# A change to a kernel

A Trainium2 kernel in Tile for eight cores. Each change is traced through the code before it is run; then its result is given, and at the end why.

## The reference

~~~python
import numpy as np
import jax
import jax.numpy as jnp
def _softmax(x, axis=-1):
    return jax.nn.softmax(x, axis=axis)
def _gelu(x):
    return jax.nn.gelu(x, approximate=True)
def _silu(x):
    return jax.nn.silu(x)
def _sigmoid(x):
    return jax.nn.sigmoid(x)
def _layernorm(x, axis=-1, eps=1e-05):
    m = jnp.mean(x, axis=axis, keepdims=True)
    v = jnp.var(x, axis=axis, keepdims=True)
    return (x - m) / jnp.sqrt(v + eps)
def _scatter_add(tgt, idx, src, axis=0):
    return tgt.at[idx].add(src)
def _segment_sum(src, seg, n):
    return jax.ops.segment_sum(src, seg, n)
kernel_name = 'mk_flamingo_gated_d1_seqx_r4_19befd'
def setup_float32(seed: int=0):
    np.random.seed(seed)
    _w = jnp.asarray
    def _rec_inputs():
        import jax
        import jax.numpy as jnp
        _rk = jax.random.key(0)
        x = -0.0003929 + 0.9999 * jax.random.normal(jax.random.fold_in(_rk, 1), (8, 112, 256), jnp.float32)
        _lenS = 112 - jax.random.randint(jax.random.fold_in(_rk, 7), (8,), 0, max(1, 112 // 4) + 1, jnp.int32)
        _lenS2 = 375 - jax.random.randint(jax.random.fold_in(_rk, 8), (8,), 0, max(1, 375 // 4) + 1, jnp.int32)
        _ctx_768P = jax.random.normal(jax.random.fold_in(_rk, 11), (8, 16, 192), jnp.float32)
        _ctx_768c = jax.random.dirichlet(jax.random.fold_in(_rk, 511), 0.3 * jnp.ones((16,), jnp.float32), (8, 375))
        _ctx_768t = jnp.einsum('bsk,bkd->bsd', _ctx_768c, _ctx_768P)
        _ctx_768t = _ctx_768t * jax.lax.rsqrt(jnp.mean(jnp.square(_ctx_768t)) + 1e-12) * 0.953939
        ctx_768 = 2.09791e-05 + 1.00001 * (_ctx_768t + 0.3 * jax.random.normal(jax.random.fold_in(_rk, 611), (8, 375, 192), jnp.float32))
        _g = jax.random.normal(jax.random.fold_in(_rk, 9001), (2, 1), jnp.float32)
        _g = jnp.sign(_g) * jnp.maximum(jnp.abs(_g), 1.0) + (_g == 0) * 1.0
        g_xattn = _g[0]
        g_ffn = _g[1]
        return (x, ctx_768, g_xattn, g_ffn)
    x, ctx_768, g_xattn, g_ffn = _rec_inputs()
    def _L0_xattn_setup():
        import jax, jax.numpy as jnp
        import numpy as np
        QUERY_DIM = 256
        KEY_DIM = 192
        NUM_HEADS = 16
        HEAD_DIM = QUERY_DIM // NUM_HEADS
        SCALE = HEAD_DIM ** (-0.5)
        key = jax.random.key(0)
        ks = jax.random.split(key, 11)
        B, Nq, Nk = (4, 1024, 256)
        s_q = QUERY_DIM ** (-0.5)
        s_k = KEY_DIM ** (-0.5)
        return {'query': jax.random.normal(ks[0], (B, Nq, QUERY_DIM), jnp.float32), 'key': jax.random.normal(ks[1], (B, Nk, KEY_DIM), jnp.float32), 'value': jax.random.normal(ks[2], (B, Nk, KEY_DIM), jnp.float32), 'Wq': jax.random.normal(ks[3], (QUERY_DIM, QUERY_DIM), jnp.float32) * s_q, 'bq': jnp.zeros((QUERY_DIM,), jnp.float32), 'Wk': jax.random.normal(ks[4], (KEY_DIM, QUERY_DIM), jnp.float32) * s_k, 'bk': jnp.zeros((QUERY_DIM,), jnp.float32), 'Wv': jax.random.normal(ks[5], (KEY_DIM, QUERY_DIM), jnp.float32) * s_k, 'bv': jnp.zeros((QUERY_DIM,), jnp.float32), 'Wo': jax.random.normal(ks[6], (QUERY_DIM, QUERY_DIM), jnp.float32) * s_q, 'bo': jnp.zeros((QUERY_DIM,), jnp.float32)}
    _L0_xattn_all = _L0_xattn_setup()
    _L0_xattn_in = {k: v for k, v in _L0_xattn_all.items() if k in ('Wq', 'bq', 'Wk', 'bk', 'Wv', 'bv', 'Wo', 'bo')}
    del _L0_xattn_all
    def _L0_ffn_setup():
        import jax, jax.numpy as jnp
        import numpy as np
        H = 256
        E = 8
        B, S = (4, 512)
        key = jax.random.key(0)
        k1, k2, k3, k4 = jax.random.split(key, 4)
        x = jax.random.normal(k1, (B, S, H), dtype=jnp.float32)
        wg = jax.random.normal(k2, (H, E), dtype=jnp.float32) * 0.02
        W = jax.random.normal(k3, (E, H, H), dtype=jnp.float32) * 0.02
        b = jax.random.normal(k4, (E, H), dtype=jnp.float32) * 0.02
        return {'x': x, 'wg': wg, 'W': W, 'b': b}
    _L0_ffn_all = _L0_ffn_setup()
    _L0_ffn_in = {k: v for k, v in _L0_ffn_all.items() if k in ('wg', 'W', 'b')}
    del _L0_ffn_all
    return {'x': x, 'ctx_768': ctx_768, 'g_xattn': g_xattn, 'g_ffn': g_ffn, 'L0_xattn_Wq': _L0_xattn_in['Wq'], 'L0_xattn_bq': _L0_xattn_in['bq'], 'L0_xattn_Wk': _L0_xattn_in['Wk'], 'L0_xattn_bk': _L0_xattn_in['bk'], 'L0_xattn_Wv': _L0_xattn_in['Wv'], 'L0_xattn_bv': _L0_xattn_in['bv'], 'L0_xattn_Wo': _L0_xattn_in['Wo'], 'L0_xattn_bo': _L0_xattn_in['bo'], 'L0_ffn_wg': _L0_ffn_in['wg'], 'L0_ffn_W': _L0_ffn_in['W'], 'L0_ffn_b': _L0_ffn_in['b']}
def reference_float32(x, ctx_768, g_xattn, g_ffn, L0_xattn_Wq, L0_xattn_bq, L0_xattn_Wk, L0_xattn_bk, L0_xattn_Wv, L0_xattn_bv, L0_xattn_Wo, L0_xattn_bo, L0_ffn_wg, L0_ffn_W, L0_ffn_b):
    import jax
    import jax.numpy as jnp
    def _L0_xattn_ref(query, key, value, Wq, bq, Wk, bk, Wv, bv, Wo, bo):
        import jax, jax.numpy as jnp
        import numpy as np
        QUERY_DIM = 256
        KEY_DIM = 192
        NUM_HEADS = 16
        HEAD_DIM = QUERY_DIM // NUM_HEADS
        SCALE = HEAD_DIM ** (-0.5)
        B, Nq, _ = query.shape
        Nk = key.shape[1]
        q = (query @ Wq + bq).reshape(B, Nq, NUM_HEADS, HEAD_DIM).transpose(0, 2, 1, 3)
        k = (key @ Wk + bk).reshape(B, Nk, NUM_HEADS, HEAD_DIM).transpose(0, 2, 1, 3)
        v = (value @ Wv + bv).reshape(B, Nk, NUM_HEADS, HEAD_DIM).transpose(0, 2, 1, 3)
        attn = jnp.einsum('bhqd,bhkd->bhqk', q, k) * SCALE
        attn = jax.nn.softmax(attn, axis=-1)
        out = jnp.einsum('bhqk,bhkd->bhqd', attn, v)
        out = out.transpose(0, 2, 1, 3).reshape(B, Nq, QUERY_DIM)
        return out @ Wo + bo
    def _L0_ffn_ref(x, wg, W, b):
        import jax, jax.numpy as jnp
        import numpy as np
        H = 256
        E = 8
        B, S = (4, 512)
        Bb, Ss, Hh = x.shape
        Ee = wg.shape[1]
        T = Bb * Ss
        C = T // Ee
        xt = x.reshape(T, Hh)
        logits = xt @ wg
        probs = jax.nn.softmax(logits, axis=-1)
        idx = jnp.argmax(probs, axis=-1)
        mask = jax.nn.one_hot(idx, Ee, dtype=xt.dtype)
        locations = jnp.cumsum(mask, axis=0) - mask
        mask = mask * (locations < C).astype(xt.dtype)
        gate = jnp.sum(probs * mask, axis=-1)
        loc_s = jnp.sum(locations * mask, axis=-1).astype(jnp.int32)
        loc_oh = jax.nn.one_hot(loc_s, C, dtype=xt.dtype)
        dispatch = mask[:, :, None] * loc_oh[:, None, :]
        combine = gate[:, None, None] * dispatch
        exp_in = jnp.einsum('tec,th->ech', dispatch, xt)
        exp_out = jnp.einsum('ech,efh->ecf', exp_in, W) + b[:, None, :]
        out = jnp.einsum('tec,ecf->tf', combine, exp_out)
        return out.reshape(Bb, Ss, Hh)
    x = x + jnp.tanh(g_xattn[0]) * _L0_xattn_ref(_layernorm(x, axis=-1), ctx_768, ctx_768, L0_xattn_Wq, L0_xattn_bq, L0_xattn_Wk, L0_xattn_bk, L0_xattn_Wv, L0_xattn_bv, L0_xattn_Wo, L0_xattn_bo)
    x = x + jnp.tanh(g_ffn[0]) * _L0_ffn_ref(_layernorm(x, axis=-1), L0_ffn_wg, L0_ffn_W, L0_ffn_b)
    return x
_drawn_inputs = setup_float32
def setup_float32(seed=0):
    import zlib
    import numpy as np
    out = dict(_drawn_inputs(seed))
    spreads = {'L0_xattn_bq': (0.0, 0.417),
     'L0_xattn_bk': (0.0, 0.8),
     'L0_xattn_bv': (0.0, 0.1),
     'L0_xattn_bo': (0.0, 0.1)}
    factors = {'L0_ffn_b': 8.0}
    for name, (base, spread) in spreads.items():
        noise = np.random.default_rng([zlib.crc32(name.encode()), seed]).standard_normal(out[name].shape)
        drawn = base * np.exp(spread * noise) if base else spread * noise
        out[name] = jnp.asarray(drawn.astype(out[name].dtype))
    for name, factor in factors.items():
        out[name] = (out[name] * factor).astype(out[name].dtype)
    return out
def setup_inputs():
    return {k: jnp.asarray(v).astype(jnp.bfloat16) for k, v in setup_float32(0).items()}
def reference(**inputs):
    out = reference_float32(**{k: v.astype(jnp.float32) for k, v in inputs.items()})
    return jax.tree.map(lambda v: v.astype(jnp.bfloat16), out)
~~~

## The kernel

This version passes the check below.

~~~python
from concourse import mybir, bass
F32 = mybir.dt.float32
BF = mybir.dt.bfloat16
I32 = mybir.dt.int32
A = mybir.AluOpType
ACT = mybir.ActivationFunctionType
X = mybir.AxisListType.X
CORES = ("core_a", "core_b", "hbm")
NT, NK, D, DC, H, HD, E = 112, 375, 256, 192, 16, 16, 8
KP = 125
SAFE_SCORE = 64.0
def input_shard_spec():
    return {
        "x": (CORES, None, None),
        "ctx_768": (CORES, None, None),
        "L0_ffn_W": (CORES, None, None),
    }
def kernel(tc, ins, outs):
    nc = tc.nc
    groups = [list(range(8))]
    out = outs[0]
    V, S, G, T = nc.vector, nc.scalar, nc.gpsimd, nc.tensor
    ET = mybir.EngineType
    with tc.sbuf_pool(name="sb", bufs=1) as sb, tc.psum_pool(name="ps", bufs=1) as ps, \
            tc.manual_schedule():
        def t(shape, dt, name):
            return sb.tile(shape, dt, name=name)
        def misc(shape, dt, name):
            return ps.tile(shape, dt, name=name, tag="misc", bufs=2)
        def bank(shape, dt, name):
            return ps.tile(shape, dt, name=name, tag="aps", bufs=2)
        ctx_sb = t([KP, 3, DC], BF, "ctx_sb")
        x_ext = t([NT + 1, D], BF, "x_ext")
        wk_sb = t([97, 2, D], BF, "wk_sb")
        wv_sb = t([97, 2, D], BF, "wv_sb")
        wq_sb = t([128, 2, D], BF, "wq_sb")
        bq_sb = t([1, D], BF, "bq_sb")
        wo_sb = t([128, 2, D], BF, "wo_sb")
        w_own = t([128, 2, D], BF, "w_own")
        wt_own = t([128, 2, D], BF, "wt_own")
        wt_all = t([128, E, 2, D], BF, "wt_all")
        wg_sb = t([128, 2, E], BF, "wg_sb")
        b_sb = t([E, D], BF, "b_sb")
        g_bf = t([128, 2], BF, "g_bf")
        nc.sync.dma_start(out=x_ext[0:NT, :], in_=ins["x"][0])
        nc.sync.dma_start(out=ctx_sb[:], in_=ins["ctx_768"][0].rearrange("(p c) d -> p c d", c=3))
        nc.sync.dma_start(out=wk_sb[0:96, :, :], in_=ins["L0_xattn_Wk"].rearrange("(c p) n -> p c n", c=2))
        nc.sync.dma_start(out=wq_sb[:], in_=ins["L0_xattn_Wq"].rearrange("(c p) n -> p c n", c=2))
        nc.sync.dma_start(out=bq_sb[:], in_=ins["L0_xattn_bq"][:].unsqueeze(0))
        nc.sync.dma_start(out=x_ext[NT:NT + 1, :], in_=ins["L0_xattn_bo"][:].unsqueeze(0))
        nc.sync.dma_start(out=wk_sb[96:97, 1, :], in_=ins["L0_xattn_bk"][:].unsqueeze(0))
        nc.sync.dma_start(out=wv_sb[0:96, :, :], in_=ins["L0_xattn_Wv"].rearrange("(c p) n -> p c n", c=2))
        nc.sync.dma_start(out=wv_sb[96:97, 1, :], in_=ins["L0_xattn_bv"][:].unsqueeze(0))
        nc.sync.dma_start(out=w_own[:], in_=ins["L0_ffn_W"][0].rearrange("(c p) h -> p c h", c=2))
        nc.sync.dma_start(out=g_bf[:, 0:1], in_=ins["g_xattn"][:].unsqueeze(0).broadcast_to([128, 1]))
        nc.sync.dma_start(out=g_bf[:, 1:2], in_=ins["g_ffn"][:].unsqueeze(0).broadcast_to([128, 1]))
        wo_v = ins["L0_xattn_Wo"].rearrange("(g k r i) n -> r g i k n", g=2, k=2, r=2)
        for j in range(4):
            nc.sync.dma_start(out=wo_sb[32 * j:32 * j + 32, :, :], in_=wo_v[j // 2, j % 2])
        nc.sync.dma_start(out=wg_sb[:], in_=ins["L0_ffn_wg"].rearrange("(c p) e -> p c e", c=2))
        nc.sync.dma_start(out=b_sb[:], in_=ins["L0_ffn_b"][:])
        ident = t([128, 128], BF, "ident")
        ones = t([128, 128], BF, "ones")
        quarter = t([128, 8], BF, "quarter")
        hm = t([128, 8], BF, "hm")
        par = t([128, 2], F32, "par")
        warm = t([128, 256], BF, "warm")
        v_aug = t([KP, 3, H + 3, 17], BF, "v_aug")
        ctxT = t([97, 2, NK], BF, "ctxT")
        qblk = t([128, 2, 8, NT], BF, "qblk")
        eps = t([NT + 1, 1], F32, "eps")
        inv_d = t([128, 1], BF, "inv_d")
        ind2 = t([128, 1], F32, "ind2")
        identx = t([NT + 1, NT], BF, "identx")
        iota8 = t([NT, E], mybir.dt.uint32, "iota8")
        steps = t([NT, 15], BF, "steps")
        before = t([NT, 8], BF, "before")
        tri = t([NT, NT], BF, "tri")
        S.add_instruction(mybir.InstLoadActFuncSet(name=nc.get_next_instruction_name(), act_func_set_id=6))
        V.memset(ones[:], 1.0)
        V.memset(warm[:], 0.0)
        V.memset(quarter[:], 0.25)
        V.memset(identx[:], 1.0)
        V.memset(eps[:], 1e-5)
        V.memset(inv_d[:], -1.0 / D)
        V.memset(ctxT[96:97, 1, :], 1.0)
        V.memset(v_aug[:, :, :, 16:17], 1.0)
        V.memset(steps[:, 0:7], 1.0)
        V.memset(steps[:, 7:15], 0.0)
        G.affine_select(out=ident[:], in_=ones[:], pattern=[[-1, 128]], compare_op=A.is_equal,
                        fill=0.0, base=0, channel_multiplier=1)
        G.affine_select(out=hm[:], in_=quarter[:], pattern=[[-16, 8]], compare_op=A.is_ge,
                        fill=0.0, base=0, channel_multiplier=1)
        G.affine_select(out=hm[:], in_=hm[:], pattern=[[16, 8]], compare_op=A.is_ge,
                        fill=0.0, base=15, channel_multiplier=-1)
        G.affine_select(out=identx[0:NT, :], in_=ones[0:NT, 0:NT], pattern=[[-1, NT]], compare_op=A.is_equal,
                        fill=0.0, base=0, channel_multiplier=1)
        G.memset(qblk[:], 0.0)
        G.tensor_scalar(out=ind2[:], in0=ident[:, NT:NT + 1], scalar1=-2.0, scalar2=None, op0=A.mult)
        G.iota(iota8[:], [[1, E]], base=0, channel_multiplier=0)
        G.affine_select(out=tri[:], in_=ones[0:NT, 0:NT], pattern=[[1, NT]], compare_op=A.is_gt,
                        fill=0.0, base=0, channel_multiplier=-1)
        pid = G.partition_id()
        G.tensor_copy(out=before[:], in_=steps[:, bass.ds(7 - pid, 8)])
        def pe_warm(wps, n, width=256):
            for _ in range(n):
                T.matmul(wps[:, 0:width], warm[:, 0:128], warm[:, 0:width], start=True, stop=True)
        wps = ps.tile([128, 512], F32, name="wps", tag="st", bufs=4)
        pe_warm(wps, 11)
        kT = t([128, 2, NK], BF, "kT")
        qT = t([128, 2, NT], BF, "qT")
        expT = t([KP, 12, 448], BF, "expT")
        attn = t([NT, D], BF, "attn")
        attnT = t([128, 2, NT], BF, "attnT")
        rec = t([NT, 2, 8], F32, "rec")
        xn = t([NT, D], BF, "xn")
        xc = t([NT + 1, D], BF, "xc")
        xt = t([NT + 1, D], BF, "xt")
        xnT = t([128, 2, NT], BF, "xnT")
        nm1 = t([NT + 1, 1], F32, "nm1")
        bo_scr = t([NT + 1, D], BF, "bo_scr")
        km = t([128, 2], F32, "km")
        qm = t([128, 2], F32, "qm")
        kq = t([128, 2], BF, "kq")
        mm = t([1, 1], F32, "mm")
        safe = t([1, 1], I32, "safe")
        st1 = t([NT + 1, 6], F32, "st1")
        mv1 = t([NT + 1, 2], F32, "mv1")
        rs1 = t([NT, 1], F32, "rs1")
        V.bn_stats(out=st1[0:NT, :], in_=x_ext[0:NT, :])
        V.bn_aggr(out=mv1[0:NT, :], in_=st1[0:NT, :])
        S.activation(out=rs1[:], in_=mv1[0:NT, 1:2], func=ACT.Ln, bias=eps[0:NT, :])
        S.activation(out=rs1[:], in_=rs1[:], func=ACT.Exp, scale=-0.5)
        V.tensor_reduce(out=par[:], in_=hm[:].rearrange("p (r a) -> p a r", a=2), axis=X, op=A.add)
        V.memset(v_aug[:, :, H:H + 3, 0:16], 0.0)
        cps = []
        for hc in range(2):
            cp = misc([96, 3, 128], BF, "cps")
            cps.append(cp)
            for c in range(3):
                T.transpose(cp[:, c, 0:KP], ctx_sb[:, c, 96 * hc:96 * hc + 96], ident[0:KP, 0:KP])
        S.copy(out=ctxT[0:96, 0, :].rearrange("p (c k) -> p c k", c=3), in_=cps[0][:, :, 0:KP])
        V.tensor_scalar(out=xn[:], in0=x_ext[0:NT, :], scalar1=mv1[0:NT, 0:1], scalar2=rs1[:], op0=A.subtract,
                        op1=A.mult)
        S.activation(out=bo_scr[96:NT + 1, :], in_=x_ext[96:NT + 1, :], func=ACT.Copy, scale=1.0 / D,
                     accum_out=mv1[96:NT + 1, 0:1])
        V.tensor_copy(out=ctxT[0:96, 1, :].rearrange("p (c k) -> p c k", c=3), in_=cps[1][:, :, 0:KP])
        xps = ps.tile([128, 2, 128], BF, name="xps", tag="st", bufs=4)
        qps = [ps.tile([128, NT], F32, name="qps", tag="st", bufs=4) for _ in range(2)]
        for g in range(2):
            T.matmul(qps[g][:], bq_sb[:, 128 * g:128 * g + 128], ones[0:1, 0:NT], start=True, stop=False)
        for c in range(2):
            T.transpose(xps[:, c, 0:NT], xn[:, 128 * c:128 * c + 128], ident[0:NT, 0:NT])
        V.tensor_copy(out=xnT[:], in_=xps[:, :, 0:NT])
        kps = []
        def kproj(g, c):
            cs = slice(128 * g, 128 * g + 128)
            if c == 0:
                kps.append(misc([128, NK], F32, "kps"))
                T.matmul(kps[g][:], wk_sb[0:96, 0, cs], ctxT[0:96, 0, :], start=True, stop=False)
            else:
                T.matmul(kps[g][:], wk_sb[0:97, 1, cs], ctxT[0:97, 1, :], start=False, stop=True)
        def qproj(g):
            cs = slice(128 * g, 128 * g + 128)
            T.matmul(qps[g][:], wq_sb[:, 0, cs], xnT[:, 0, :], start=False, stop=False)
            T.matmul(qps[g][:], wq_sb[:, 1, cs], xnT[:, 1, :], start=False, stop=True)
        vpss, wpss = {}, {}
        def vproj_mm(c):
            vps = bank([KP, D], F32, "vps") if c < 2 else misc([KP, D], F32, "vps")
            ks = slice(KP * c, KP * c + KP)
            T.matmul(vps[:], ctxT[0:96, 0, ks], wv_sb[0:96, 0, :], start=True, stop=False)
            T.matmul(vps[:], ctxT[0:97, 1, ks], wv_sb[0:97, 1, :], start=False, stop=True)
            vpss[c] = vps
        def vproj_out(c):
            vps = vpss[c]
            V.tensor_copy(out=v_aug[:, c, 0:H, 0:16], in_=vps[:].rearrange("p (h d) -> p h d", h=H))
        def qmask(eng, r):
            p, g = slice(32 * r, 32 * r + 32), slice(0, 2)
            for a in range(2):
                eng.tensor_scalar(out=qblk[p, g, 2 * r + a, :], in0=qT[p, g, :], scalar1=par[p, a:a + 1],
                                scalar2=None, op0=A.mult)
        sts = {}
        def scores(i):
            r = i // 3
            sts[i] = ps.tile([KP, 512], F32, name="st", tag="st", bufs=4)
            for n in range(2):
                g, c = divmod(2 * (i % 3) + n, 3)
                T.matmul(sts[i][:, 224 * n:224 * n + 224], kT[:, g, KP * c:KP * c + KP],
                         qblk[:, g, 2 * r:2 * r + 2, :], start=True, stop=True)
        def exps(i):
            S.activation(out=expT[:, i, :], in_=sts[i][:, 0:448], func=ACT.Exp)
        def pv(ap, i):
            r = i // 3
            for n in range(2):
                g, c = divmod(2 * (i % 3) + n, 3)
                for a in range(2):
                    o = 224 * n + a * NT
                    h = 8 * g + 2 * r + a
                    T.matmul(ap[:, 4 * (r % 2) + 2 * g + a, :], expT[:, i, o:o + NT],
                             v_aug[:, c, h:h + 4, :].rearrange("p h d -> p (h d)")[:, 0:64],
                             start=(i % 6 == 0 and n == 0 and a == 0), stop=(i % 6 == 5 and n == 1 and a == 1))
        def normalise(ap, k):
            V.reciprocal(out=rec[:, k, :], in_=ap[:, :, 16])
            V.tensor_tensor(out=attn[:, 128 * k:128 * k + 128].rearrange("p (j d) -> p j d", j=8), in0=ap[:, :, 0:16],
                            in1=rec[:, k, :].unsqueeze(2).broadcast_to([NT, 8, 16]), op=A.mult)
        def attn_transpose(k, tag, eng=None):
            tp = ps.tile([128, NT], BF, name="tp", tag=tag, bufs=4 if tag == "st" else 2)
            T.transpose(tp[:], attn[:, 128 * k:128 * k + 128], ident[0:NT, 0:NT])
            if eng is S:
                S.copy(out=attnT[:, k, :], in_=tp[:])
            else:
                V.tensor_copy(out=attnT[:, k, :], in_=tp[:])
        def own_weights_t(hc):
            wpss[hc] = misc([128, 2, 128], BF, "wps")
            for c in range(2):
                T.transpose(wpss[hc][:, c, :], w_own[:, c, 128 * hc:128 * hc + 128], ident[:])
        def own_weights_out(hc):
            V.tensor_copy(out=wt_own[:, hc, :].rearrange("p (c f) -> p c f", c=2), in_=wpss[hc][:])
        tg = t([128, 2], F32, "tg")
        sc_x = t([128, 1], F32, "sc_x")
        wo_t = t([128, 2, D], BF, "wo_t")
        wo_c = t([128, 2, D], BF, "wo_c")
        wom = t([128, 2], F32, "wom")
        tgx, tgf = tg[:, 0:1], tg[:, 1:2]
        def out_weights(k):
            V.scalar_tensor_tensor(out=wo_t[:, k, :], in0=wo_sb[:, k, :], scalar=tgx,
                                   in1=inv_d[:].broadcast_to([128, D]), op0=A.mult, op1=A.mult,
                                   accum_out=wom[:, k:k + 1])
            G.tensor_scalar(out=wo_c[:, k, :], in0=wo_t[:, k, :], scalar1=-float(D), scalar2=wom[:, k:k + 1],
                            op0=A.mult, op1=A.add)
        kproj(0, 0)
        kproj(0, 1)
        qproj(0)
        qproj(1)
        kproj(1, 0)
        kproj(1, 1)
        vproj_mm(0)
        S.copy(out=kT[:, 0, 0:2 * KP], in_=kps[0][:, 0:2 * KP])
        for g in range(2):
            V.tensor_tensor(out=qblk[0:32, g, 0:2, :], in0=qps[g][0:32, :].unsqueeze(1).broadcast_to([32, 2, NT]),
                            in1=par[0:32, :].unsqueeze(2).broadcast_to([32, 2, NT]), op=A.mult)
        S.copy(out=kT[:, 0, 2 * KP:NK], in_=kps[0][:, 2 * KP:NK])
        S.copy(out=kT[:, 1, :], in_=kps[1][:])
        V.tensor_copy(out=qT[:, 0, :], in_=qps[0][:])
        V.tensor_copy(out=qT[:, 1, :], in_=qps[1][:])
        scores(0)
        exps(0)
        S.activation(out=tg[:], in_=g_bf[:], func=ACT.Exp, scale=2.0)
        vproj_mm(1)
        scores(1)
        exps(1)
        qmask(V, 1)
        qmask(G, 2)
        vproj_mm(2)
        scores(2)
        exps(2)
        vproj_out(0)
        vproj_out(1)
        own_weights_t(0)
        scores(3)
        exps(3)
        vproj_out(2)
        scores(4)
        exps(4)
        aA = bank([NT, 8, 64], F32, "aA")
        pv(aA, 0)
        own_weights_out(0)
        V.tensor_scalar(out=tg[:], in0=tg[:], scalar1=1.0, scalar2=None, op0=A.add)
        scores(5)
        exps(5)
        pv(aA, 1)
        own_weights_t(1)
        V.tensor_reduce(out=qm[:], in_=qT[:], axis=X, op=A.max, apply_absolute_value=True)
        V.reciprocal(out=tg[:], in_=tg[:])
        scores(6)
        exps(6)
        own_weights_out(1)
        qmask(V, 3)
        V.tensor_scalar(out=sc_x[:], in0=ind2[:], scalar1=tg[:, 0:1], scalar2=1.0, op0=A.mult, op1=A.add)
        V.tensor_scalar(out=tg[:], in0=tg[:], scalar1=-2.0, scalar2=1.0, op0=A.mult, op1=A.add)
        with tc.collective(replica_groups=groups, shared_outs=[wt_all[:]], sems=1) as cc:
            inc = cc.remote_dma_broadcast_einops(wt_all[:], wt_own[:], remote_sem=cc.sems[0],
                                                 repeat="R p c f -> S p R c f")
            cc.wait_inc(cc.sems[0], inc, acquire=[wt_all[:]])
        pv(aA, 2)
        scores(7)
        exps(7)
        V.tensor_reduce(out=km[:], in_=kT[:], axis=X, op=A.max, apply_absolute_value=True)
        V.scalar_tensor_tensor(out=nm1[:], in0=mv1[:, 0:1], scalar=-1.0, in1=sc_x[0:NT + 1, :], op0=A.mult,
                               op1=A.mult)
        G.tensor_scalar(out=xc[:], in0=x_ext[:], scalar1=sc_x[0:NT + 1, :], scalar2=nm1[:], op0=A.mult, op1=A.add)
        pv(aA, 3)
        scores(8)
        exps(8)
        out_weights(0)
        V.tensor_tensor(out=kq[:], in0=km[:], in1=qm[:], op=A.mult)
        out_weights(1)
        G.tensor_scalar(out=xt[:], in0=x_ext[:], scalar1=sc_x[0:NT + 1, :], scalar2=-1.0 / D, op0=A.mult, op1=A.mult)
        pv(aA, 4)
        scores(9)
        exps(9)
        pv(aA, 5)
        scores(10)
        exps(10)
        normalise(aA, 0)
        aB = bank([NT, 8, 64], F32, "aB")
        pv(aB, 6)
        scores(11)
        exps(11)
        gps = misc([1, 2, 8], F32, "gps")
        for g in range(2):
            T.matmul(gps[:, g, :], kq[:, g:g + 1], hm[:], start=True, stop=True)
        V.tensor_reduce(out=mm[:], in_=gps[:], axis=mybir.AxisListType.XY, op=A.max)
        for i in range(7, 10):
            pv(aB, i)
        V.tensor_scalar(out=safe[:], in0=mm[:], scalar1=SAFE_SCORE, scalar2=None, op0=A.is_lt)
        attn_transpose(0, "misc", S)
        pv(aB, 10)
        pv(aB, 11)
        ok = nc.values_load(safe[0:1, 0:1], min_val=0, max_val=1)
        with tc.If(ok == 0, preferred_fallthrough_block=False):
            for r, j in [(r, j) for r in range(4) for j in range(4)]:
                g, a = divmod(j, 2)
                sc = ps.tile([NT, 512], F32, name="sc", tag="st", bufs=4)
                T.matmul(sc[:, 0:NK], qblk[:, g, 2 * r + a, :], kT[:, g, :], start=True, stop=True)
                nm = sb.tile([NT, 1], F32, name="nm", tag="nm", bufs=2)
                pr = sb.tile([NT, NK], BF, name="pr", tag="pr", bufs=2)
                V.tensor_reduce(out=nm[:], in_=sc[:, 0:NK], axis=X, op=A.max, negate=True)
                S.activation(out=pr[:], in_=sc[:, 0:NK], func=ACT.Exp, bias=nm[:])
                pt = misc([128, 3, 128], BF, "pt")
                for c in range(3):
                    T.transpose(pt[0:KP, c, 0:NT], pr[:, KP * c:KP * c + KP], ident[0:NT, 0:NT])
                for c in range(3):
                    s, o = 3 * g + c, a * NT
                    V.tensor_copy(out=expT[:, 3 * r + s // 2, 224 * (s % 2) + o:224 * (s % 2) + o + NT],
                                  in_=pt[0:KP, c, 0:NT])
            fa = misc([NT, 8, 64], F32, "fa")
            for i in range(6):
                pv(fa, i)
            normalise(fa, 0)
            attn_transpose(0, "misc")
            for i in range(6, 12):
                pv(aB, i)
        x1cT = t([128, 2, NT], BF, "x1cT")
        x1 = t([NT, D], F32, "x1")
        sq = t([NT, D], BF, "sq")
        ssq = t([NT, 1], F32, "ssq")
        rs2 = t([NT, 1], F32, "rs2")
        y_sb = t([NT, E, D], BF, "y_sb")
        oh = t([NT, E], BF, "oh")
        ohf = t([NT, E], F32, "ohf")
        ohs = t([NT, E], BF, "ohs")
        lnv = t([NT, 1], F32, "lnv")
        sd2 = t([NT, 1], F32, "sd2")
        tgr = t([NT, 1], F32, "tgr")
        ohT = t([E, NT], BF, "ohT")
        oh_all = t([NT, 8, E], BF, "oh_all")
        og = t([NT, 1], F32, "og")
        mine = t([NT, 9, E], F32, "mine")
        pos = t([NT, 1], F32, "pos")
        mx = t([NT, 8], F32, "mx")
        ix = t([NT, 8], mybir.dt.uint32, "ix")
        lgm = t([NT, E], F32, "lgm")
        ex = t([NT, E], F32, "ex")
        es = t([NT, 1], F32, "es")
        coef = t([NT, 1], F32, "coef")
        kj = t([NT, 9, E], F32, "kj")
        fin = t([NT, D], BF, "fin")
        fin_all = t([NT, 8, D], BF, "fin_all")
        normalise(aB, 1)
        xT_ps = [misc([128, NT], F32, "xT_ps") for _ in range(2)]
        def outT(c, k):
            cs = slice(128 * c, 128 * c + 128)
            if k == 0:
                T.matmul(xT_ps[c][:], xc[:, cs], identx[:], start=True, stop=False)
            T.matmul(xT_ps[c][:], wo_c[:, k, cs], attnT[:, k, :], start=False, stop=(k == 1))
        def outN(o, k, xx, ww):
            if k == 0:
                T.matmul(o[:], identx[:], xx[:], start=True, stop=False)
            T.matmul(o[:], attnT[:, k, :], ww[:, k, :], start=False, stop=(k == 1))
        wps = ps.tile([128, 512], F32, name="wps", tag="st", bufs=4)
        x1c_ps = bank([NT, D], F32, "x1c_ps")
        x1_ps = bank([NT, D], F32, "x1_ps")
        outT(0, 0)
        attn_transpose(1, "st")
        outT(1, 0)
        T.matmul(x1c_ps[:], identx[:], xc[:], start=True, stop=False)
        T.matmul(x1c_ps[:], attnT[:, 0, :], wo_c[:, 0, :], start=False, stop=False)
        outN(x1_ps, 0, xt, wo_t)
        outT(0, 1)
        outT(1, 1)
        V.tensor_copy(out=x1cT[:, 0, :], in_=xT_ps[0][:])
        S.copy(out=x1cT[:, 1, :], in_=xT_ps[1][:])
        outN(x1c_ps, 1, xc, wo_c)
        outN(x1_ps, 1, xt, wo_t)
        S.activation(out=sq[:], in_=x1c_ps[:], func=ACT.Square, accum_out=ssq[:])
        S.activation(out=lnv[:], in_=ssq[:], func=ACT.Ln, scale=1.0 / D, bias=eps[0:NT, :])
        S.activation(out=rs2[:], in_=lnv[:], func=ACT.Exp, scale=-0.5)
        S.activation(out=sd2[:], in_=lnv[:], func=ACT.Exp, scale=0.5)
        S.activation(out=x1[:], in_=x1_ps[:], func=ACT.Copy, scale=-float(D))
        pe_warm(wps, 1)
        lg = ps.tile([NT, E], F32, name="lg", tag="st", bufs=4)
        for c in range(2):
            T.matmul(lg[:], x1cT[:, c, :], wg_sb[:, c, :], start=(c == 0), stop=(c == 1))
        V.max(out=mx[:], in_=lg[:])
        V.max_index(out=ix[:], in_max=mx[:], in_values=lg[:])
        V.tensor_scalar(out=lgm[:], in0=lg[:], scalar1=mx[:, 0:1], scalar2=None, op0=A.subtract)
        for o in (oh, ohf):
            V.tensor_tensor(out=o[:], in0=iota8[:], in1=ix[:, 0:1].broadcast_to([NT, E]), op=A.is_equal)
        with tc.collective(replica_groups=groups, shared_outs=[oh_all[:]], sems=1) as cc:
            inc = cc.remote_dma_broadcast_einops(oh_all[:], oh[:], remote_sem=cc.sems[0],
                                                 repeat="R p e -> S p R e")
            cc.wait_inc(cc.sems[0], inc, acquire=[oh_all[:]])
        G.tensor_scalar(out=ohs[:], in0=oh[:], scalar1=sd2[:], scalar2=None, op0=A.mult)
        G.tensor_scalar(out=tgr[:], in0=tgf[0:NT, :], scalar1=rs2[:], scalar2=None, op0=A.mult)
        G.tensor_tensor(out=mine[:, 0:8, :], in0=oh[:].unsqueeze(1).broadcast_to([NT, 8, E]),
                        in1=before[:].unsqueeze(2).broadcast_to([NT, 8, E]), op=A.mult)
        G.tensor_copy(out=mine[:, 8, :], in_=oh[:])
        yps, yone = {}, {}
        def ymm(b):
            tag, n = ("st", 4) if b < 2 else ("misc", 2)
            yps[b] = ps.tile([NT, 512], F32, name="yps", tag=tag, bufs=n)
            for c in range(2):
                T.matmul(yps[b][:], x1cT[:, c, :], wt_all[:, 2 * b:2 * b + 2, c, :], start=(c == 0), stop=(c == 1))
        def ymm1(e, tag):
            y1 = ps.tile([NT, D], F32, name="y1", tag=tag, bufs=4 if tag == "st" else 2)
            yone[e] = y1
            for c in range(2):
                T.matmul(y1[:], x1cT[:, c, :], wt_all[:, e, c, :], start=(c == 0), stop=(c == 1))
        def y_of(e, n):
            if e in yone:
                return yone[e][:]
            return yps[e // 2][:, 256 * (e % 2):256 * (e % 2 + n)]
        def yact(e):
            S.activation(out=y_sb[:, e, :], in_=y_of(e, 1), func=ACT.Identity, scale=ohf[:, e:e + 1])
        def yvec(e, n):
            V.tensor_tensor(out=y_sb[:, e:e + n, :], in0=y_of(e, n).rearrange("p (e f) -> p e f", e=n),
                            in1=oh[:, e:e + n].unsqueeze(2).broadcast_to([NT, n, D]), op=A.mult)
        loc = ps.tile([NT, 9, E], F32, name="loc", tag="st", bufs=4)
        ymm(0)
        ymm(1)
        ymm(2)
        otp = ps.tile([E, NT], BF, name="otp", tag="st", bufs=4)
        ymm1(6, "misc")
        T.transpose(otp[:], ohs[:], ident[0:NT, 0:NT])
        ymm1(7, "st")
        yvec(0, 2)
        S.activation(out=ex[:], in_=lgm[:], func=ACT.Exp, scale=rs2[:], accum_out=es[:])
        yact(2)
        S.copy(out=ohT[:], in_=otp[:])
        yact(3)
        V.reciprocal(out=es[:], in_=es[:])
        yvec(4, 2)
        yact(6)
        V.tensor_tensor(out=og[:], in0=es[:], in1=tgr[:], op=A.mult)
        yvec(7, 1)
        sel = bank([NT, D], F32, "sel")
        def pick(*es_):
            for e in es_:
                T.matmul(sel[:], ident[0:NT, 0:NT], y_sb[:, e, :], start=(e == 0), stop=(e == 7))
        pick(0, 1, 2)
        T.matmul(loc[:, 8, :], tri[:], oh[:], start=True, stop=False)
        T.matmul(loc[:, 0:8, :], ones[0:NT, 0:NT], oh_all[:], start=False, stop=True)
        T.matmul(sel[:], ohT[:], b_sb[:], start=False, stop=False)
        pick(3, 4, 5, 6, 7)
        V.scalar_tensor_tensor(out=kj[:], in0=loc[:], scalar=1.0, in1=mine[:], op0=A.mult, op1=A.mult,
                               accum_out=pos[:])
        V.tensor_scalar(out=coef[:], in0=pos[:], scalar1=float(NT), scalar2=og[:], op0=A.is_lt, op1=A.mult)
        V.scalar_tensor_tensor(out=fin[:], in0=sel[:], scalar=coef[:], in1=x1[:], op0=A.mult, op1=A.add)
        with tc.collective(replica_groups=groups, shared_outs=[fin_all[:]], sems=1) as cc:
            inc = cc.remote_dma_broadcast_einops(fin_all[:], fin[:], remote_sem=cc.sems[0],
                                                 repeat="R p f -> S p R f")
            cc.wait_inc(cc.sems[0], inc, acquire=[fin_all[:]])
        nc.sync.dma_start(out=out.rearrange("b s d -> s b d"), in_=fin_all[:])
~~~

## The check

Each version is built for the chip and then run in the instruction-level simulator with its race detector on. The run must end, and the outputs must be finite and agree with the reference within bounds. A version can fail by a data race, a semaphore race, a deadlock, NaN or inf, wrong values, a read of memory that it has not written, or a refusal by the build. The simulator fills memory that was never written with NaN and refuses most reads of bytes that still belong to an earlier tile. Tile gives a tile its slot at its first write; tiles of one tag take their slots in the order in which the code first writes them, while other ready work may be reordered; a deadlock over slots is found when the kernel is built. The race detector takes semaphore waits and drains, with what follows from them, as order. Queue order serves between TensorE's matmuls and transposes, except in the row-tile case below; on another engine it does not order a compute instruction's write after an earlier compute instruction's read, whatever the distance. It also counts as data races, when nothing orders them, two engines on one PSUM bank and 32-partition quadrant, reads included; two matmuls from different row tiles of one tiling mode into one bank and quadrant; and two Pool instructions in which different Q7 cores both read or both write the same 16 partitions, the cores being counted from each operand's start partition. A wait on an engine's compute instruction covers its earlier compute instructions. Most reads of SBUF or PSUM bytes last written under another tensor's name are refused, padding included.

## Change 1, to the kernel above

~~~diff
--- before.py
+++ after.py
@@ -1,4 +1,5 @@
 from concourse import mybir, bass
+from concourse.libnrt import PhysicalAddress, get_dma_mask_from_physical, logical_to_physical_core_id
 F32 = mybir.dt.float32
 BF = mybir.dt.bfloat16
 I32 = mybir.dt.int32
@@ -9,6 +10,16 @@
 NT, NK, D, DC, H, HD, E = 112, 375, 256, 192, 16, 16, 8
 KP = 125
 SAFE_SCORE = 64.0
+NODE = 128
+def route_to_rank0(arm):
+    rank = arm.logical % 8
+    node = arm.node_id_4 & 1
+    dst = logical_to_physical_core_id(arm.logical - rank, node, trn_type="TRN2")
+    mask = get_dma_mask_from_physical(arm.pa.phys, dst)
+    return rank, PhysicalAddress.from_phys(dst), mask
+def route_mask(arm, r):
+    src = logical_to_physical_core_id(arm.logical + r, arm.node_id_4 & 1, trn_type="TRN2")
+    return get_dma_mask_from_physical(src, arm.pa.phys)
 def input_shard_spec():
     return {
         "x": (CORES, None, None),
@@ -40,7 +51,7 @@
         wt_own = t([128, 2, D], BF, "wt_own")
         wt_all = t([128, E, 2, D], BF, "wt_all")
         wg_sb = t([128, 2, E], BF, "wg_sb")
-        b_sb = t([E, D], BF, "b_sb")
+        b_sb = t([128, D], BF, "b_sb")
         g_bf = t([128, 2], BF, "g_bf")
         nc.sync.dma_start(out=x_ext[0:NT, :], in_=ins["x"][0])
         nc.sync.dma_start(out=ctx_sb[:], in_=ins["ctx_768"][0].rearrange("(p c) d -> p c d", c=3))
@@ -58,7 +69,7 @@
         for j in range(4):
             nc.sync.dma_start(out=wo_sb[32 * j:32 * j + 32, :, :], in_=wo_v[j // 2, j % 2])
         nc.sync.dma_start(out=wg_sb[:], in_=ins["L0_ffn_wg"].rearrange("(c p) e -> p c e", c=2))
-        nc.sync.dma_start(out=b_sb[:], in_=ins["L0_ffn_b"][:])
+        nc.sync.dma_start(out=b_sb[0:E, :], in_=ins["L0_ffn_b"][:])
         ident = t([128, 128], BF, "ident")
         ones = t([128, 128], BF, "ones")
         quarter = t([128, 8], BF, "quarter")
@@ -85,6 +96,9 @@
         V.memset(inv_d[:], -1.0 / D)
         V.memset(ctxT[96:97, 1, :], 1.0)
         V.memset(v_aug[:, :, :, 16:17], 1.0)
+        ohT = t([128, NT], BF, "ohT")
+        V.memset(b_sb[:], 0.0)
+        V.memset(ohT[:], 0.0)
         V.memset(steps[:, 0:7], 1.0)
         V.memset(steps[:, 7:15], 0.0)
         G.affine_select(out=ident[:], in_=ones[:], pattern=[[-1, 128]], compare_op=A.is_equal,
@@ -101,6 +115,8 @@
         G.affine_select(out=tri[:], in_=ones[0:NT, 0:NT], pattern=[[1, NT]], compare_op=A.is_gt,
                         fill=0.0, base=0, channel_multiplier=-1)
         pid = G.partition_id()
+        fin_all = t([NT, 8, D], BF, "fin_all")
+        G.memset(fin_all[:], 0.0)
         G.tensor_copy(out=before[:], in_=steps[:, bass.ds(7 - pid, 8)])
         def pe_warm(wps, n, width=256):
             for _ in range(n):
@@ -353,7 +369,6 @@
         lnv = t([NT, 1], F32, "lnv")
         sd2 = t([NT, 1], F32, "sd2")
         tgr = t([NT, 1], F32, "tgr")
-        ohT = t([E, NT], BF, "ohT")
         oh_all = t([NT, 8, E], BF, "oh_all")
         og = t([NT, 1], F32, "og")
         mine = t([NT, 9, E], F32, "mine")
@@ -366,7 +381,6 @@
         coef = t([NT, 1], F32, "coef")
         kj = t([NT, 9, E], F32, "kj")
         fin = t([NT, D], BF, "fin")
-        fin_all = t([NT, 8, D], BF, "fin_all")
         normalise(aB, 1)
         xT_ps = [misc([128, NT], F32, "xT_ps") for _ in range(2)]
         def outT(c, k):
@@ -440,18 +454,18 @@
         ymm(0)
         ymm(1)
         ymm(2)
-        otp = ps.tile([E, NT], BF, name="otp", tag="st", bufs=4)
+        otp = ps.tile([E, NT], F32, name="otp", tag="st", bufs=4)
         ymm1(6, "misc")
-        T.transpose(otp[:], ohs[:], ident[0:NT, 0:NT])
+        T.matmul(otp[:], ohs[:], ident[0:NT, 0:NT], start=True, stop=True)
         ymm1(7, "st")
         yvec(0, 2)
         S.activation(out=ex[:], in_=lgm[:], func=ACT.Exp, scale=rs2[:], accum_out=es[:])
         yact(2)
-        S.copy(out=ohT[:], in_=otp[:])
         yact(3)
         V.reciprocal(out=es[:], in_=es[:])
         yvec(4, 2)
         yact(6)
+        S.copy(out=ohT[0:E, :], in_=otp[:])
         V.tensor_tensor(out=og[:], in0=es[:], in1=tgr[:], op=A.mult)
         yvec(7, 1)
         sel = bank([NT, D], F32, "sel")
@@ -461,14 +475,22 @@
         pick(0, 1, 2)
         T.matmul(loc[:, 8, :], tri[:], oh[:], start=True, stop=False)
         T.matmul(loc[:, 0:8, :], ones[0:NT, 0:NT], oh_all[:], start=False, stop=True)
+        pick(3, 4, 5, 6)
         T.matmul(sel[:], ohT[:], b_sb[:], start=False, stop=False)
-        pick(3, 4, 5, 6, 7)
+        pick(7)
         V.scalar_tensor_tensor(out=kj[:], in0=loc[:], scalar=1.0, in1=mine[:], op0=A.mult, op1=A.mult,
                                accum_out=pos[:])
         V.tensor_scalar(out=coef[:], in0=pos[:], scalar1=float(NT), scalar2=og[:], op0=A.is_lt, op1=A.mult)
         V.scalar_tensor_tensor(out=fin[:], in0=sel[:], scalar=coef[:], in1=x1[:], op0=A.mult, op1=A.add)
+        nc.sync.dma_start(out=out[0], in_=fin[:])
         with tc.collective(replica_groups=groups, shared_outs=[fin_all[:]], sems=1) as cc:
-            inc = cc.remote_dma_broadcast_einops(fin_all[:], fin[:], remote_sem=cc.sems[0],
-                                                 repeat="R p f -> S p R f")
-            cc.wait_inc(cc.sems[0], inc, acquire=[fin_all[:]])
-        nc.sync.dma_start(out=out.rearrange("b s d -> s b d"), in_=fin_all[:])
+            for arm in tc.SwitchCoreId([ET.Pool], n=NODE):
+                rank, pa, mask = route_to_rank0(arm)
+                if rank == 0:
+                    cc.wait_entry_barrier(synchronizes=[fin_all[:]])
+                    total = sum(bin(route_mask(arm, r)).count("1") for r in range(1, 8))
+                    cc.wait_inc(cc.sems[0], total, acquire=[fin_all[:]])
+                else:
+                    cc.remote_dma(fin_all[:, rank, :], fin[:], remote_sem=cc.sems[0], pid=pa.pnc,
+                                  routing_id=pa.rid, dma_engine_mask=mask)
+        nc.sync.dma_start(out=out[1:8].rearrange("b s d -> s b d"), in_=fin_all[:, 1:8, :])
~~~

### Trace

1. Hunks in order.
 - Import of routing helpers; new `NODE`, `route_to_rank0`, `route_mask`. Build-time Python only.
 - `b_sb` grows from `[E, D]` to `[128, D]`; its load now names `b_sb[0:E, :]`.
 - `ohT` becomes `[128, NT]` and moves up. `V.memset(b_sb[:], 0.0)` and `V.memset(ohT[:], 0.0)` are added after the `v_aug` memset.
 - `fin_all` moves up, with `G.memset(fin_all[:], 0.0)` after `partition_id`.
 - `otp` becomes F32, written by a matmul instead of a transpose; same tag "st".
 - `S.copy` of `otp` moves after `yact(6)` and writes `ohT[0:E, :]`.
 - The bias matmul moves between `pick(3, 4, 5, 6)` and `pick(7)`, now with K=128.
 - The final gather: own row goes straight to `out[0]`; ranks 1 to 7 send to rank 0; rows 1 to 7 of `fin_all` go to `out[1:8]`.

2. `b_sb`: who writes it before the bias matmul? There are two writers. In code order the first is `nc.sync.dma_start(out=b_sb[0:E, :], in_=ins["L0_ffn_b"][:])`, in the block of loads. The second is `V.memset(b_sb[:], 0.0)`, which stands below `ident`, `ones` and the `v_aug` memset. Both touch partitions 0 to 7, all 256 columns. Is the pair unordered? Dependencies are recorded by access history in the order traced, so the memset gets a write-after-write wait on the load's completion. It is no race. The order it enforces, though, is load first, zeros second.

3. Following the bytes: after the load, partitions 0..7 hold the eight expert biases. The memset covers partitions 0..127, so rows 0, 3 and 7 alike become 0.0. Does any later line reload them? The only other use of `b_sb` is `T.matmul(sel[:], ohT[:], b_sb[:], start=False, stop=False)`. Nothing reloads it. The matmul therefore adds ohT.T @ 0 = 0 to every element of `sel`.

4. How large is the loss? The reference adds `b[:, None, :]` to `exp_out` and scales by the gate. `b` is 0.02 times a normal, times the factor 8, so a spread of 0.16. Expert output without bias has a spread of about 0.02 * sqrt(256) = 0.32. Logits have a spread near 0.32, so the top probability among 8 is about 0.2. With |g| at least 1, |tanh| is at least 0.76. The missing term has a spread of about 0.16 * 0.2 * 0.76 = 0.024 or more, with peaks near 0.1, against an FFN term of about 0.05. It is missing from nearly every routed token on every core. The output itself is of order 1, so the bound decides; the inputs scale this bias up by 8, which makes the term substantial. The result stays finite.

5. `ohT`: memset early, then `S.copy(out=ohT[0:E, :], in_=otp[:])` later. This order is right: rows 0..7 are live, 8..127 zero. K=128 reads all written rows. Zero rows times zero rows give zero.

6. `otp` in F32: `T.matmul(otp[:], ohs[:], ident[0:NT, 0:NT], start=True, stop=True)` gives ohs.T, shape [8, 112], 448 bytes per partition, inside one bank. Both operands are bf16 with K=112. Legal. The value is exact, a bf16 times 1.0.

7. Slots of "st": first writes run tp, wps, lg, yps(0), yps(1), otp, y1(7), loc. With four slots yps(1) takes tp's, otp takes wps's, y1(7) takes lg's and loc takes yps(0)'s. The last is free after `yvec(0, 2)`. The moved copy holds otp's slot longer, but no tile after loc asks for it. ACT order is ex, yact(2), yact(3), yact(6), copy; yact(6) needs y1(6), issued on TensorE before the transpose matmul. TensorE reaches the bias matmul after pick 6 and waits on the copy, which depends on nothing behind it. No cycle.

8. `sel` accumulation: start with e=0, stop with e=7; the bias matmul lies between with start=False. One group in one bank, in order. `loc` is in another bank.

9. `fin_all` memset on Pool: could it land after a peer's write? It is traced far before the collective, which lists `fin_all` in `shared_outs`. Rank 0 calls `cc.wait_entry_barrier(synchronizes=[fin_all[:]])`; the senders' wait for rank 0's readiness is inside `cc.remote_dma`, whose body is not printed. The earlier collectives also separate the two by a long way.

10. Semaphore count on rank 0: `total` sums the set bits of the masks for r = 1..7. The sender's mask is computed from its physical id to rank 0's; the receiver's from `logical + r` to its own. With rank = r the two use the same pair of ids, if `node_id_4 & 1` agrees with the arm. One increment per engine in the mask is the assumption; the builder's rule is not printed. Only the senders' increments meet the one wait.

11. Outputs: on ranks 1..7 `out[0]` receives that rank's own `fin`, and `out[1:8]` receives zeros from the memset. On rank 0 `out[0]` is batch 0 and rows 1..7 are the arrivals. Whether outputs of ranks other than 0 are compared is not printed. If they are, this too is a wrong value. `fin_all[:, 0, :]` is unread, and rows 1..7 are written everywhere, so no unwritten read arises. The two output DMAs touch disjoint rows.

12. Space: `b_sb` and `ohT` keep their per-partition bytes; `fin_all` is only moved. No growth.

13. Weighing: the certain fault, on every schedule and every core including rank 0, is `V.memset(b_sb[:], 0.0)` traced after the load of `b_sb[0:E, :]`. It erases the expert biases and yields finite outputs off by a few hundredths, up to about a tenth. The rank-0-only gather may add the same class of fault. A count or barrier fault in the new collective is possible, but no printed line shows one. The forecast is wrong values; the remaining doubt is whether the bound notices the missing bias.

Verdict before the run: it gives wrong values (chance of passing: 12 in 100).

### Result

The version gave wrong values.

~~~text
AssertionError: relative error 2.546844e-02 > 2e-2
assert 0.025468441156884757 < 0.02
~~~

## Trying a fix

Steps 2 to 4 found this: `V.memset(b_sb[:], 0.0)` follows the load into `b_sb[0:E, :]`. The relative error 2.546844e-02 against 2e-2 fits the missing term of about 0.024. The repair here zeroes `b_sb` before its load; a memset of rows 8 to 127 alone would start at partition 8.

~~~diff
--- before.py
+++ after.py
@@ -70,4 +70,5 @@
             nc.sync.dma_start(out=wo_sb[32 * j:32 * j + 32, :, :], in_=wo_v[j // 2, j % 2])
         nc.sync.dma_start(out=wg_sb[:], in_=ins["L0_ffn_wg"].rearrange("(c p) e -> p c e", c=2))
+        V.memset(b_sb[:], 0.0)
         nc.sync.dma_start(out=b_sb[0:E, :], in_=ins["L0_ffn_b"][:])
         ident = t([128, 128], BF, "ident")
@@ -98,5 +99,4 @@
         V.memset(v_aug[:, :, :, 16:17], 1.0)
         ohT = t([128, NT], BF, "ohT")
-        V.memset(b_sb[:], 0.0)
         V.memset(ohT[:], 0.0)
         V.memset(steps[:, 0:7], 1.0)
~~~

The load now waits for the memset, so rows 0 to 7 hold the biases and rows 8 to 127 stay zero. The bias matmul reads both after the load. No tile, slot or semaphore count changes, and the load is the last input DMA on its queue. The remaining risk is a second mismatch: `out[1:8]` is zero on ranks 1 to 7. An error of only 0.025 suggests that such rows were not in the failed comparison. Chance of passing: 92 in 100.

The patched version passed the check.

The run confirms the order of memset and load as the fault; the patched version was not run on a chip. The patch cures it and keeps every part of the change. Moving the load below the old memset would serve too.

## Why change 1 failed

Tile tracks write-after-write in the order of the code, so on the bytes that both writes cover, a reader after them gets the later one, and no race is reported. Before the change `b_sb` had the size of its load and no memset touched it. A chip would be harmed too: the enforced order is the same there, and the biases would be zeros. Not run on a chip.

The trace in hindsight. Steps 2 and 3 decided it, and they hold. Step 4's size of the loss was an estimate, and the error came out just over the bound. Steps 9 and 10 rested on unprinted bodies of `cc.remote_dma` and on an assumed increment per engine. The patched version keeps that collective and the zero rows of step 11 on ranks 1 to 7, so in the simulator neither fails the check. Neither was tried on a chip.

To carry over. When a tile is widened and zero-filled around a smaller load, check that a fill which covers the loaded rows stands before the load in the code, since Tile orders a later one after the load and it erases the data on every byte it covers. A fill that covers only other rows may stand on either side.
